# A change to a kernel

A Trainium2 kernel in Tile. Each change is traced through the code before it is run; then its result is given, and at the end why.

## The inputs

From the reference program:

~~~python
kernel_name = 'mk_gnn_resnorm_d1_gnn_r8_718a2d'
~~~

The reference program's inputs, by name, type and shape:

~~~text
x: float32 [6250, 64]
src: int32 [206250]
dst: int32 [206250]
edge_attr_64: float32 [206250, 64]
L0_gnn_Wq: float32 [3, 64, 64]
L0_gnn_bq: float32 [3, 64]
L0_gnn_Wk: float32 [3, 64, 64]
L0_gnn_bk: float32 [3, 64]
L0_gnn_Wv: float32 [3, 64, 64]
L0_gnn_bv: float32 [3, 64]
L0_gnn_We: float32 [3, 64, 64]
L0_gnn_Ws: float32 [3, 64, 64]
L0_gnn_bs: float32 [3, 64]
L0_gnn_ln_gamma: float32 [2, 64]
L0_gnn_ln_beta: float32 [2, 64]
~~~

## The kernel

This version passes the check below. Parts that the changes do not touch are left out, as marked.

~~~python
from collections import deque
from contextlib import ExitStack
from functools import partial
import concourse.bass as bass
import concourse.tile as tile
from concourse import mybir
from concourse.bass import ds
from concourse.masks import make_identity
from concourse._compat import with_exitstack
F32 = mybir.dt.float32
I32 = mybir.dt.int32
BF16 = mybir.dt.bfloat16
# ... lines 13 to 28 left out
BITS = 5
FAR = 2.0**100
GS = 4
# ... lines 32 to 45 left out
NQ = NW * KB
# ... lines 47 to 74 left out
):
    nc = tc.nc
    N = out.shape[0]
    NB = x.shape[0] // P
    NC = dst.shape[0]
    GS = 4
# ... lines 81 to 85 left out
    psum = ctx.enter_context(tc.tile_pool(name="psum", bufs=2, space=bass.MemoryType.PSUM))
# ... lines 87 to 127 left out
    with tc.tile_pool(name="plan", bufs=1) as plan:
# ... lines 129 to 161 left out
        nc.vector.tensor_tensor(span[:, 2:3], span[:, 1:2], span[:, 0:1], ALU.subtract)
# ... lines 163 to 181 left out
        if NB > 1:
            nc.vector.tensor_tensor(shift[:, 1:], shift[:, 1:], end[:, : NB - 1], ALU.subtract)
            nc.vector.tensor_tensor(step[:, : NB - 1], shift[:, 1:], shift[:, : NB - 1], ALU.subtract)
# ... lines 185 to 209 left out
    def norm(pool, t, i):
# ... lines 211 to 214 left out
        nc.vector.tensor_tensor(t, t, stat.unsqueeze(2).to_broadcast([P, NB, D]), ALU.subtract)
# ... lines 216 to 224 left out
    for layer in range(L):
        table = dram.tile([NB * P, 2 * D], F32, name=f"table{layer}")
        with tc.tile_pool(name=f"node{layer}", bufs=2) as work:
# ... lines 228 to 231 left out
                xT = work.tile([D, GS * P], F32, name="xT")
# ... lines 233 to 259 left out
        with tc.tile_pool(name=f"ahead{layer}", bufs=1) as ahead, tc.tile_pool(name=f"edge{layer}", bufs=2) as work:
# ... lines 261 to 282 left out
            def attend(pipe, iv, loaded):
# ... lines 284 to 294 left out
                nc.scalar.copy(q, qq[:, ds(b * P, P)])
# ... lines 296 to 299 left out
                nc.scalar.copy(featT, pt)
# ... lines 301 to 339 left out
        with tc.tile_pool(name=f"post{layer}", bufs=2) as work:
# ... lines 341 to 343 left out
            for g, n in groups:
# ... lines 345 to 355 left out
                nc.scalar.copy(wT[:, : n * P], pt[:, : n * P])
# ... lines 357 to 370 left out
    with tc.tile_pool(name="end", bufs=1) as work:
# ... lines 372 to 375 left out
        nc.vector.tensor_tensor(y, y, top.unsqueeze(2).to_broadcast([P, NB, D]), ALU.subtract)
# ... lines 377 to 381 left out
        nc.vector.tensor_tensor(y, y, lse.unsqueeze(2).to_broadcast([P, NB, D]), ALU.subtract)
# ... lines 383 to 409 left out
):
    nc = tc.nc
    N = out.shape[0]
    NB = x.shape[0] // P
    tiles = dst.shape[0] * T
# ... lines 415 to 430 left out
    for g, n in groups:
        f = min(1.0, (g + n) * P / N)
        slack = 1.0 + 6.0 * (NC * CR * f * (1.0 - f)) ** 0.5 / CR
        done.append(min(NC, int(-(-f * NC // 1) + slack)))
# ... lines 435 to 446 left out
    inputs = ctx.enter_context(tc.tile_pool(name="inputs", bufs=1))
# ... lines 448 to 454 left out
    nodes = ctx.enter_context(tc.tile_pool(name="nodes", bufs=2))
    early = ctx.enter_context(ExitStack())
    sorts = early.enter_context(tc.tile_pool(name="sorts", bufs=2))
    psum = [early.enter_context(tc.tile_pool(name="psum0", bufs=1, space=bass.MemoryType.PSUM))]
    stock = [early.enter_context(tc.tile_pool(name="picks0", bufs=2))]
# ... lines 460 to 467 left out
    HB = NQ // 2
    parts = [inputs.tile([P, 2, HB, D], F32R, name="parts")]
# ... lines 470 to 510 left out
    def fetch(layer, k):
# ... lines 512 to 524 left out
        if not placed(layer, k):
            n = m * size(k)
            here = (
# ... lines 528 to 531 left out
            for i in range(0, n, HT) if k < NT else (0,):
# ... lines 533 to 535 left out
                nc.sync.dma_start(here[:, i : i + t], ea[e0 : e0 + t * P].rearrange(order, p=P))
# ... lines 537 to 572 left out
        pending.extend((layer, k, c) for c in range(batches[k][1]))
    def release(layer, upto, copy=nc.vector.tensor_copy):
        while pending and pending[0][0] == layer and pending[0][1] * LB + pending[0][2] < upto:
            layer, k, c = pending.pop(0)
# ... lines 577 to 579 left out
            copy(gate[:, :n], index[:, i : i + n])
# ... lines 581 to 612 left out
    def relay(j0, j1):
        turned = work.tile([P, LB, CE], F32, name="featT", bufs=2).rearrange("p c e -> p (c e)")
        fresh = given[:, j0:j1]
        nc.scalar.copy(fresh, fresh.bitcast(I32))
        blocks = [(j, min(P, j1 - j)) for j in range(j0, j1, P)]
        for i in range(0, len(blocks), 4):
# ... lines 619 to 623 left out
            for a, b, n in ([(0, len(some), P)] if n == P else [(0, len(some) - 1, P), (len(some) - 1, len(some), n)]):
                if a < b:
                    nc.scalar.copy(turned[:n, (i + a) * P : (i + b) * P], pt[:n, a * P : b * P])
# ... lines 627 to 637 left out
    def relaid(h0, n, at):
# ... lines 639 to 645 left out
        nc.scalar.copy(
# ... lines 647 to 650 left out
    def relay_rest():
# ... lines 652 to 654 left out
        for i, here in enumerate(waits):
            if i + 1 < len(waits):
                next(waits[i + 1])
            for _ in here:
# ... lines 659 to 707 left out
    def locate(k, m):
        half = HE // 4 if k else P
        for i in range(CE // half):
# ... lines 711 to 721 left out
            for b in reversed(range(BITS)):
                here = start[:, at] if b == BITS - 1 else place
                nc.vector.tensor_scalar(bits[:m, b, :], here[:m], 2.0**b, None, ALU.is_ge)
                if b:
                    nc.vector.scalar_tensor_tensor(place[:m], bits[:m, b, :], -(2.0**b), here[:m], ALU.mult, ALU.add)
# ... lines 727 to 744 left out
    for j in range(LB):
        here = strip(j)
        for at in (j * (BITS + 1), P + j * W):
            nc.vector.tensor_copy(code[here, at : at + BITS + 1], bit[here, :])
        nc.vector.tensor_scalar(
            code[here, P + j * W + BITS : P + j * W + BITS + 1], bit[here, BITS:], float(BITS + 1), None, ALU.add
# ... lines 751 to 781 left out
    for k in range(NK):
        n = min(P, NC - k * P)
        nc.vector.tensor_scalar(level[:n, k : k + 1], dsts[k][:n, 0:1], lag[:n], None, ALU.subtract)
# ... lines 785 to 795 left out
    nc.vector.tensor_tensor(
# ... lines 797 to 799 left out
        ALU.subtract,
# ... lines 801 to 811 left out
    def mask_out(k):
        n = min(P, NC - k * P)
        nc.vector.tensor_scalar(
            start[:n, k * CE : (k + 1) * CE], dsts[k][:n], float(N), lows[:n, k : k + 1], ALU.min, ALU.subtract
        )
    eq = const.tile([D, L, P], F32, name="eq")
    be = const.tile([P, L], F32, name="be")
# ... lines 819 to 908 left out
        at = [ident[:, i::W] for i in range(ROW_K + 1)]
# ... lines 910 to 921 left out
    def mark(g):
# ... lines 923 to 936 left out
        by = "p (h i) -> p h i"
# ... lines 938 to 946 left out
        nc.scalar.copy(misc[:, ROW_B - 1], whole_b)
        yield from pause(2)
        nc.vector.tensor_scalar(whole_t, whole_b, 171, None, ALU.mult)
        nc.scalar.copy(misc[:, ROW_P - 1], whole_p)
# ... lines 951 to 977 left out
        while n_half > 1:
# ... lines 979 to 992 left out
        nc.scalar.copy(wide, el)
# ... lines 994 to 1004 left out
        nc.vector.tensor_tensor(
            pos.rearrange(by, i=HT), spot.unsqueeze(1).to_broadcast([P, H, HT]), taken, ALU.subtract
# ... lines 1007 to 1034 left out
        if len(marks) == NG:
            vacant.append(True)
# ... lines 1037 to 1039 left out
    class Part:
# ... lines 1041 to 1049 left out
        def prepare(self, stage):
            def upper(whole):
                return whole.bitcast(BF16)[:, :, 1::2]
            if stage == 0:
                self.rest = sorts.tile([P, 2, HT * D], F32, name="rest", bufs=2)
                nc.vector.tensor_tensor(self.rest, self.raw, upper(self.raw), ALU.subtract)
            elif stage == 1:
                end = sorts.tile([P, 2, HT * D], BF16, name="end", bufs=2)
                nc.vector.tensor_tensor(end, self.rest, upper(self.rest), ALU.subtract)
                self.thirds = upper(self.raw), upper(self.rest), end
    class Move:
        def __init__(self, k, n):
# ... lines 1062 to 1065 left out
            self.parts = [Part(self, h, i) for h in range(2) for i in range(2)]
        def impress(self):
# ... lines 1068 to 1070 left out
            nc.scalar.copy(self.stamp[:, :, :BITS], misc[:, :BITS, spots].rearrange("p r c -> p c r"))
            nc.scalar.copy(
# ... lines 1073 to 1079 left out
        def products(self, h, i):
# ... lines 1081 to 1092 left out
            for t in range(HT):
                for part in range(3):
                    for j in range(2):
                        nc.tensor.matmul(
                            px[j * D : (j + 1) * D, :HE],
                            self.parts[2 * h + i].thirds[part][:, j, t * D : (t + 1) * D],
# ... lines 1099 to 1102 left out
        def drain(self, h, i):
# ... lines 1104 to 1107 left out
            if i:
                if not h:
                    self.to = sorts.tile([P, CE], BF16, name="to", bufs=1)
                nc.scalar.copy(halves(self.to), spread(self.pm))
            if not h:
                self.eT[i] = sorts.tile([P, CE], F32, name="eT")
            nc.scalar.copy(halves(self.eT[i]), spread(self.px))
            if h:
                nc.scalar.dma_start(eaS[self.k, :, :, i].rearrange("j d e -> (j d) e"), self.eT[i])
        def across(self, i, h):
# ... lines 1118 to 1122 left out
            if placed(0, self.k):
                eN = filled[self.k][:, 2 * i * TC * D : 2 * (i + 1) * TC * D]
                here = eN.rearrange("p (j t d) -> p t j d", j=2, d=D)[:, there]
            else:
                eN = sorts.tile([P, HE], F32, name="turned", bufs=3)
                here = eN.rearrange("p (j t d) -> p t j d", j=2, d=D)
            nc.scalar.copy(here, pn[:, :HE].rearrange("p (t j d) -> p t j d", j=2, d=D))
# ... lines 1130 to 1146 left out
        def index(self):
# ... lines 1148 to 1168 left out
            nc.scalar.copy(key.rearrange("c t e -> c (t e)"), pk.rearrange("c t q e -> c (t q e)"))
# ... lines 1170 to 1178 left out
                if ACROSS[h, i, t] == (1, 1):
                    crossed.add(self.k)
    opened = []
    ACROSS = {(0, 0, 0): (0, 0), (0, 0, 1): (0, 1), (0, 1, 0): (1, 0), (0, 1, 1): (1, 1)}
    def sorter():
        ks = list(range(U0, NT))
        for k, at in enumerate(LATER):
            ks.insert(at, k)
        assert U0 == len(LATER) and LATER[0]
        moves = [Move(k, n) for n, k in enumerate(ks)]
        marked = []
        for move in moves:
            g = move.c0 // GC
            if g not in [a for a, _ in marked]:
                marked.append((g, move))
        todo = [part for move in moves for part in move.parts]
        steps = [(part, t) for part in todo for t in range(HT)]
        for part in todo[:4]:
            part.load()
        tools()
        yield
        for idle in mark(marked.pop(0)[0]):
            if not idle:
                yield
        for stage in range(2):
            todo[0].prepare(stage)
        moves[0].impress()
        def hit(s, j):
            part, t = steps[s]
            part.move.hit(part.h, 2 * part.i + j, t)
        for s in range(2):
            for j in range(2):
                hit(s, j)
        opened.append(True)
        yield
        marking = iter(())
        for n, move in enumerate(moves):
            if marked and (n + AHEAD >= len(moves) or marked[0][1] in moves[: n + AHEAD + 1]):
                for _ in marking:
                    pass
                marking = mark(marked.pop(0)[0])
            for s in range(n * 4 * HT, (n + 1) * 4 * HT):
                part, t = steps[s]
                if part is move.parts[3] and not t and n + 1 < len(moves):
                    for _ in marking if moves[n + 1].c0 // GC not in marks else ():
                        pass
                    moves[n + 1].impress()
                for j in range(2):
                    if s + 2 < len(steps):
                        hit(s + 2, j)
                    weave()
                    if not j or n < 2:
                        next(marking, None)
                if t == 1:
                    move.products(part.h, part.i)
                if n:
                    moves[n - 1].put(part.h, part.i, t)
                if t == 1:
                    move.drain(part.h, part.i)
                q = s // HT
                if q + 1 < len(todo):
                    todo[q + 1].prepare(t)
                    weave()
                if t == 1 and q and q + 3 < len(todo):
                    todo[q + 3].load()
                next(marking, None)
                yield
        for part in moves[-1].parts:
            for t in range(HT):
                moves[-1].put(part.h, part.i, t)
        opened.append(True)
        yield
        least = small.tile([1, 1], F32, name="least", bufs=1)
        nc.vector.tensor_reduce(least, few, AX.X, ALU.min)
        nc.vector.tensor_scalar(least, least, float(NW * QUOTA), None, ALU.is_lt)
        nc.vector.tensor_tensor(worst, worst, least, ALU.max)
        nc.vector.tensor_copy(irregular, worst)
    woven = deque()
    def weave(n=1):
        while n and woven:
# ... lines 1259 to 1271 stand in the diff
        for w in range(0, HB // GS, 2):
            ys = [nodes.tile([P, GS, D], F32, name="y") for _ in range(2)]
            for i, y in enumerate(ys):
                nc.sync.dma_start(y, blocks_of(0, w + i))
            yield
            for i, y in enumerate(ys):
                split(w + i, y)
# ... lines 1279 to 1289 stand in the diff
            lacking.pop(0)
            y = start[:, w % SLOTS * GS * D :][:, : GS * D].rearrange("p (j d) -> p j d", d=D)
            nc.sync.dma_start(y, blocks_of(layer, w))
            held.append((w, y))
    class Picker:
        def __init__(self, layer):
            self.layer = layer
            self.wide = LB if layer else 2
            self.plan = {k: (below(layer, k), picked(layer, k)) for k in range(len(batches)) if picked(layer, k)}
            self.span = 2 if layer else 1
            self.todo = [
                (k, range(t, min(t + self.span, most)))
                for k, (low, most) in self.plan.items()
                for t in range(low, most, self.span)
            ]
            self.free = list(range(2))
            self.hots = {}
            self.which = {}
            self.stage = {}
            self.quarter = 0
            self.late = []
            self.ended = []
            self.ready = set(keys)
        def aim(self):
            while self.free and self.todo and (self.layer, self.todo[0][0]) in self.ready:
                k, those = self.todo.pop(0)
                if k not in self.which:
                    m = NP * LB
                    which = small.tile([P, m, KB], F32, name="which", bufs=2)
                    nc.vector.tensor_tensor(
                        which,
                        kbs[:, k].rearrange("p v c -> p (v c)").unsqueeze(2).to_broadcast([P, m, KB]),
                        four.unsqueeze(1).to_broadcast([P, m, KB]),
                        ALU.is_equal,
                    )
                    self.which[k] = which.rearrange("p (t r) b -> p t r b", t=NP)
                at = self.free.pop(0)
                n = len(those) * LB * P
                hot = stock[0].tile([P, self.span * LB * P], F32R, name=f"hot{at}", bufs=1)
                first = (those[0] - self.plan[k][0]) * LB * P
                nc.vector.tensor_scalar(
                    hot[:, :n], keys[self.layer, k][:, first : first + n], count, None, ALU.is_equal
                )
                for i, t in enumerate(those):
                    self.hots[k, t] = at, hot[:, i * LB * P :][:, : LB * P], t == those[-1]
        def evacuate(self):
            if not self.late:
                return
            k, t, r0, px, which = self.late.pop()
            low, most = self.plan[k]
            found = self.stage[k][:, t - low, r0 : r0 + self.wide]
            which = which[:, t, r0 : r0 + self.wide]
            def choose(b):
                if not b:
                    nc.vector.tensor_copy(found, px[:, :, 0])
                    return
                nc.vector.copy_predicated(
                    found,
                    which[:, :, b].bitcast(I32).unsqueeze(2).to_broadcast([P, self.wide, D]),
                    px[:, :, b],
                )
                if b == KB - 1 and t + 1 == most and r0 + self.wide == LB:
                    self.ended.append(k)
            woven.extend((k, partial(choose, b)) for b in range(KB))
            if self.layer or len(opened) > 1:
                weave(KB)
        def flush(self, k):
            self.evacuate()
            weave(len(woven))
            while self.ended:
                self.settle(self.ended.pop(0))
        def settle(self, k):
            if whole(self.layer, k):
                return
            low, most = self.plan[k]
            for q in range(LB):
                there = slice(q * W, (q + 1) * W)
                for t in range(low, most):
                    nc.scalar.copy(
                        inner[self.layer, k][there, t].rearrange("p (a b) d -> p a b d", a=2),
                        turned_by(self.stage[k][there, t - low], q),
                    )
        def hand(self, k):
            most = picked(self.layer, k)
            for q in range(LB):
                there = slice(q * W, (q + 1) * W)
                copy = nc.vector.tensor_copy if self.layer and q < 2 else nc.scalar.copy
                copy(
# ... lines 1378 to 1385 left out
        def batch(self, k):
            for i, (t, r0) in enumerate(self.picks(k)):
# ... lines 1388 to 1395 left out
                for v in range(self.wide):
                    r = t * WT + r0 + v
                    those = parts[r // (NW // 2)]
# ... lines 1399 to 1407 left out
                if r0 + self.wide == LB:
                    del self.hots[k, t]
                    if ended:
                        self.free.append(at)
                self.late.append((k, t, r0, px, self.which[k]))
# ... lines 1413 to 1416 left out
            self.which.pop(k, None)
# ... lines 1418 to 1430 left out
            elif g // GS < L:
                widen(g // GS)
            yield
        for k in range(1, NK):
            mask_out(k)
            yield
        yield from locate(NK - 1, NC - (NK - 1) * P)
    def project(layer, g, n, y):
        pt = ps("a")
        for j in range(n):
            nc.tensor.transpose(pt[:D, j * P : (j + 1) * P], y[:, j, :], ident)
        xT = nodes.tile([D, GS * P], F32, name="xT", bufs=1)
        nc.vector.tensor_copy(xT[:, : n * P], pt[:D, : n * P])
        yield
        pe = ps("a")
        nc.tensor.matmul(pe[:, : n * P], eq[:, layer, :], xT[:, : n * P], start=True, stop=True)
        qs = nodes.tile([P, GS * P], F32, name="qs", bufs=1)
        nc.scalar.activation(qs[:, : n * P], pe[:, : n * P], AF.Identity, bias=be[:, layer : layer + 1])
        if layer:
            yield
        nc.sync.dma_start(qq[layer][:, g * P : (g + n) * P], qs[:, : n * P])
        yield
        pk = ps("node")[:, : n * (D + 1)].rearrange("p (j c) -> p j c", j=n)
        for j in range(n):
            nc.tensor.matmul(pk[:, j, :], xT[:, j * P : (j + 1) * P], ws[:, layer, :], start=True, stop=True)
        skip = nodes.tile([P, GS, D + 1], F32, name="skip", bufs=1)[:, :n]
        nc.vector.tensor_tensor(skip, pk, sb[:, layer : layer + 1, :].to_broadcast([P, n, D + 1]), ALU.add)
        yield
        nc.sync.dma_start(skS[layer][:, g : g + n, :], skip)
    def begin(g, n):
        y = entered.get(g)
        if y is None:
            y = rows_of(g, n)
            yield
        yield from project(0, g, n, y)
    def norm(t, n, i, more=False):
        stat = small.tile([P, GS, nc.vector.BN_STATS_DIM], F32, name="stat")
        mv = small.tile([P, GS, nc.vector.BN_AGGR_DIM], F32, name="mv")
        for j in range(n):
            nc.vector.bn_stats(out=stat[:, j, :], in_=t[:, j, :])
        weave()
        for j in range(n):
            nc.vector.bn_aggr(out=mv[:, j, :], in_=stat[:, j, :])
        dev = small.tile([P, GS], F32, name="dev")[:, :n]
        nc.scalar.activation(dev, mv[:, :n, 1], AF.Sqrt, bias=eps)
        if more:
            nc.scalar.preload_act_table(AF.Exp)
        yield
        nc.vector.reciprocal(dev, dev)
        for j in range(n):
            nc.vector.tensor_scalar(
                t[:, j, :], t[:, j, :], mv[:, j, 0:1], dev[:, j : j + 1], ALU.subtract, ALU.mult
            )
        if i is not None:
            for k, op in ((0, ALU.mult), (1, ALU.add)):
                weave()
                nc.vector.tensor_tensor(t, t, gb[:, i, k : k + 1, :].to_broadcast([P, n, D]), op)
    def finish(layer, g, n):
        at_end = g + n == NB
        sk = nodes.tile([P, GS, D + 1], F32, name="sk", bufs=1)[:, :n]
        nc.sync.dma_start(sk, skS[layer][:, g : g + n, :])
        xr = rows_of(g, n) if layer == L - 1 else None
        both = nodes.tile([P, 2, GS, R], F32, name="both", bufs=1)
        for h in range(2):
            nc.sync.dma_start(
                both[:, h, :n, :],
                tables[h][g * P : (g + n) * P, :].rearrange("(j p) c -> p j c", p=P),
            )
        yield
        if not at_end and g + 2 * GS > NB:
            for _ in range(3):
                yield
        mm = small.tile([P, 2, GS], F32, name="mm")[:, :, :n]
        qb = sk[:, :, D].unsqueeze(1).to_broadcast([P, 2, n])
        nc.vector.tensor_tensor(mm, qb, both[:, :, :n, P], ALU.subtract)
        weave()
        top = small.tile([P, GS], F32, name="top")[:, :n]
        nc.vector.tensor_tensor(top, mm[:, 0], mm[:, 1], ALU.max)
        weave()
        nc.vector.tensor_tensor(mm, mm, top.unsqueeze(1).to_broadcast([P, 2, n]), ALU.subtract)
# ... lines 1511 to 1517 stand in the diff
        )
        weave()
        nc.vector.tensor_tensor(w[:, 0, :n], w[:, 0, :n], w[:, 1, :n], ALU.add)
        yield
        pt = ps("a")
        for j in range(n):
            nc.tensor.transpose(pt[:, j * P : (j + 1) * P], w[:, 0, j, :], ident)
        wT = nodes.tile([P, GS * P], F32, name="wT", bufs=1)
        nc.scalar.copy(wT[:, : n * P], pt[:, : n * P])
        el = small.tile([P, 2, GS], F32, name="el")[:, :, :n]
        nc.vector.tensor_tensor(el, mm, both[:, :, :n, P + 1], ALU.mult)
        inv = small.tile([P, GS], F32, name="inv")
        has = small.tile([P, GS], F32, name="has")[:, :n]
        weave()
        nc.vector.tensor_tensor(has, el[:, 0], el[:, 1], ALU.add)
        weave()
        nc.vector.tensor_scalar(inv[:, :n], has, 1.0e-30, None, ALU.max)
        weave()
        nc.vector.reciprocal(inv[:, :n], inv[:, :n])
        weave()
        nc.vector.tensor_tensor(has, has, inv[:, :n], ALU.mult)
        y = nodes.tile([P, GS, D], F32, name="y")[:, :n]
        nc.vector.tensor_tensor(
            y,
            bvb[:, layer : layer + 1, :].to_broadcast([P, n, D]),
            has.unsqueeze(2).to_broadcast([P, n, D]),
            ALU.mult,
        )
        nc.vector.tensor_tensor(y, y, sk[:, :, :D], ALU.add)
        yield
        po = ps("node")[:, : n * D].rearrange("p (j d) -> p j d", d=D)
        for j in range(n):
            nc.tensor.matmul(po[:, j, :], wT[:, j * P : (j + 1) * P], ve[:, layer, :], start=True, stop=True)
        for j in range(n):
            nc.vector.scalar_tensor_tensor(
                y[:, j, :], po[:, j, :], inv[:, j : j + 1], y[:, j, :], ALU.mult, ALU.add
            )
        weave()
        nc.vector.tensor_scalar(y, y, 0.0, None, ALU.max)
        weave()
        if layer < L - 1:
            yield from norm(y, n, layer, not at_end and g + 2 * GS > NB)
            if not at_end:
                yield
            nc.sync.dma_start(
                xts[layer + 1][g * P : (g + n) * P, :].rearrange("(j p) d -> p j d", p=P), y
# ... lines 1564 to 1569 stand in the diff
        nc.vector.tensor_reduce(top, y, AX.X, ALU.max)
        nc.vector.tensor_tensor(y, y, top.unsqueeze(2).to_broadcast([P, n, D]), ALU.subtract)
        ex = stock[0].tile([P, GS, D], F32, name="ex", bufs=1)[:, :n]
        nc.scalar.activation(ex, y, AF.Exp)
        if at_end:
            nc.scalar.preload_act_table(AF.Ln)
        nc.vector.tensor_tensor(y, y, xr, ALU.add)
        yield
        lse = small.tile([P, GS], F32, name="lse")
        nc.vector.tensor_reduce(lse[:, :n], ex, AX.X, ALU.add)
        nc.scalar.activation(lse[:, :n], lse[:, :n], AF.Ln)
        if at_end:
            nc.scalar.preload_act_table(AF.Sqrt)
        yield
        for j in range(n):
            nc.vector.tensor_scalar(y[:, j, :], y[:, j, :], lse[:, j : j + 1], None, ALU.subtract)
        yield from norm(y, n, None, not at_end and g + 2 * GS > NB)
        full = min(n, N // P - g)
        if full:
            nc.sync.dma_start(out[g * P : (g + full) * P, :].rearrange("(j p) d -> p j d", p=P), y[:, :full])
        if full < n:
            nc.sync.dma_start(out[(g + full) * P :, :], y[: N - (g + full) * P, full, :])
    active = []
    ending = []
    written = set()
    def advance(those=None):
        those = active if those is None else those
        for g in list(those):
            if next(g, those) is those:
                those.remove(g)
    class Unit:
        def __init__(self, layer, c, m):
            self.layer, self.c, self.m = layer, c, m
            self.rows = m * W
            self.k = c // LB
            self.tiles = size(self.k)
            self.cols = self.tiles * P
            cut = min(HT, self.tiles // 2) * P
            self.halves = [slice(0, cut), slice(cut, self.cols)]
            self.q = ahead.tile([P, REACH], F32, name="q")
            self.placed = placed(layer, self.k)
            self.plain = not layer and not self.placed
        def shade(self):
            if self.placed:
                self.mask = tos.tile([P, CE], BF16, name="shade")
                nc.sync.dma_start(self.mask, maskS[self.k])
        def cover(self):
            n = self.m * (BITS + 1)
            self.mask = tos.tile([P, CE], BF16, name="shade")
            to = self.mask
            nc.sync.dma_start(to[:n, :], places[self.c : self.c + self.m].rearrange("c b e -> (c b) e"))
        def uncode(self):
            n = self.m * (BITS + 1)
            to = self.mask
            for cols in self.halves:
                w = cols.stop - cols.start
                pc = ps("a")
                nc.tensor.matmul(pc[: self.rows, :w], codeT[:n, : self.rows], to[:n, cols], start=True, stop=True)
                nc.scalar.copy(self.mask[: self.rows, cols], pc[: self.rows, :w])
        def ask(self):
            n = REACH if self.m > 1 else W
            self.b = nc.values_load(
                base[0:1, self.k : self.k + 1],
                engines=(ENG.SP,),
                min_val=0,
                max_val=NB * P,
                skip_runtime_bounds_check_because="the least of a unit's nodes, NB*128 at most",
            )
            nc.sync.dma_start(self.q[:, :n], qq[self.layer][:, ds(self.b, n)])
        def across(self):
            if not self.placed:
                self.cover()
            assert self.layer or not self.placed or self.k in moved
            self.turned = work.tile([P, LB, CE], F32, name="featT", bufs=2)
            if not self.plain:
                self.edges(True)
            self.jobs = self.plan()
        def edges(self, back):
            if self.m > 1:
                kept = eaS[self.k].rearrange("j d i e -> d j (i e)")
                here = self.turned[D:].rearrange("d (j i) e -> d j (i e)", j=2)
            else:
                kept = eaS[self.k, 0, :, 0, : self.cols]
                here = self.turned[D:, 0, : self.cols]
            if back:
                nc.sync.dma_start(here, kept)
            else:
                nc.sync.dma_start(kept, here)
        def plan(self):
# ... lines 1659 to 1662 left out
            if low == 2:
                jobs.append(partial(self.mixed, range(2), range(2)))
# ... lines 1665 to 1667 left out
        def plainly(self, j):
            batch = loaded[self.layer, self.k]
            for cols in self.halves:
# ... lines 1671 to 1675 left out
                nc.scalar.copy(self.turned[:, slot(j), cols], pt[:, :w])
        def pair(self, t):
# ... lines 1678 to 1685 left out
            for h in range(min(2, self.m)):
                nc.scalar.copy(
# ... lines 1688 to 1690 left out
        def mixed(self, sides, those):
# ... lines 1692 to 1699 left out
            for a, i in enumerate(sides):
                for h in range(2):
                    here = self.turned[:D, slot(2 * i + h)]
                    nc.scalar.copy(
                        bass.AP(
                            here.tensor,
                            here.offset,
                            [
                                here.ap[0],
# ... lines 1709 to 1813 left out
        def weights(self, h):
# ... lines 1815 to 1826 left out
            nc.scalar.copy(self.probT[:, t0 : t0 + m, :n], p_t[:, :, :n])
        def turned_weights(self):
# ... lines 1829 to 1835 left out
            if sizes[0] == sizes[1]:
                nc.scalar.copy(
                    self.probT[:, : self.tiles, :n].rearrange("p (h t) n -> p h t n", h=2), p_t[:, :, : sizes[0], :n]
                )
            else:
                for h, m in enumerate(sizes):
                    nc.scalar.copy(self.probT[:, h * sizes[0] :][:, :m, :n], p_t[:, h, :m, :n])
        def sums(self):
# ... lines 1844 to 1853 left out
            nc.scalar.copy(self.part[: self.rows, :P], p_g[: self.rows, :])
# ... lines 1855 to 1891 left out
    while not opened:
# ... lines 1893 to 1902 left out
    waiting = [begin(g, n) for g, n in groups[2:]]
    chunks = {}
    NU = len(units)
    def ask(layer, u):
        if u < NU:
# ... lines 1908 to 1910 left out
    def serve():
        while rooms:
            layer, k = rooms[0]
            if k < NU:
                if not (layer, k) in loaded:
                    fetch(layer, k)
                if not layer and placed(0, k) and k not in moved:
                    return
                await_turn(layer, k)
            elif layer + 1 < L and k - NU < FB:
                if not layer and k - NU not in crossed:
                    return
                fetch(layer + 1, k - NU)
            rooms.pop(0)
    def room(layer, k):
        rooms.append((layer, k))
        serve()
    def move(n):
        for _ in range(n):
            next(sorting, None)
            serve()
    keys = {}
    def decode(layer, k):
        low = LB * below(layer, k)
        n = LB * picked(layer, k) - low if k < NT else 0
        if n and (layer, k) not in keys and (layer or k in moved):
            room = LB * PICKS[layer] * P
            keys[layer, k] = stock[0].tile([P, room], mybir.dt.uint8, name="keys")
            nc.sync.dma_start(
                keys[layer, k][:, : n * P],
                keyS[k].rearrange("t c e -> (t c e)")[low * P : (low + n) * P].partition_broadcast(P),
            )
    class Line:
        def __init__(self, layer):
            self.layer = layer
            self.todo = list(zip(done, groups))
            self.stored = self.summed = 0
            self.halved = -1
        def sums(self, u):
            if u < 0:
                return
            chunks[self.layer, u].sums()
            self.summed = u + 1
        def refill(self, u):
            if u >= 0:
                room(self.layer, u + FB)
        def weights(self, u, h):
            if u >= 0:
                chunks[self.layer, u].weights(h)
        def products(self, u, h):
            if u >= 0 and not (h and chunks[self.layer, u].joined()):
                chunks[self.layer, u].scores(h)
        def most(self, u, h):
            if u >= 0:
                chunks[self.layer, u].most(h)
        def powers(self, u):
            if u >= 0:
                chunks[self.layer, u].powers()
        def scores(self, u, h):
            self.products(u, h)
            self.most(u, h)
            if h or chunks[self.layer, u].joined():
                if h and chunks[self.layer, u].joined():
                    return
                self.powers(u)
        def begun(self):
            for u in range(self.stored, self.summed):
                chunks[self.layer, u].store(0)
                self.halved = u
        def store(self):
            for u in range(self.stored, self.summed):
                chunks[self.layer, u].store(1 if self.halved == u else None)
                self.stored = u + 1
            ended = sum(units[self.stored - 1]) if self.stored else 0
            while self.todo and self.todo[0][0] <= ended:
                ending.append(finish(self.layer, *self.todo.pop(0)[1]))
    def step(n=1):
        for _ in range(n):
            advance()
    current = [0]
    def close_up(n=1):
# ... lines 1992 to 1998 stand in the diff
    chunks[0, 0].shade()
    serve()
    for layer in range(L):
        emptied.clear()
        line = Line(layer)
        def free(u, j):
            lead = 2 * LB if not layer else min(2 * LB, LB + u)
            release(layer, u * LB + j + (0 if not layer else 1) + lead, nc.scalar.copy)
        if not layer:
            picker = Picker(layer)
        for u in range(NU - 2):
            this = chunks[layer, u]
            picking = picker.batch(u + 1)
            n = len(picker.picks(u + 1))
            pace = 0 if layer else 4 if u < SPREAD else 3
            if layer:
                this.turn(0)
            if layer:
                line.products(u - 1, 0)
            line.sums(u - 2)
            if not layer:
                line.products(u - 1, 0)
            if waiting:
                active.append(waiting.pop(0))
            for j in range(LB):
                picker.quarter = j
                if j == 2 and not layer:
                    line.weights(u - 1, 0)
                if j == 1 and layer:
                    line.powers(u - 1)
                if j == 2 and layer:
                    line.weights(u - 1, 0)
                if j or not layer:
                    this.turn(j)
                if j == 0:
                    line.refill(u - 2)
                free(u, j)
                if j == 0 and layer:
                    line.most(u - 1, 0)
                if j == 1:
                    line.begun()
                a, b = -(-n * j // LB), -(-n * (j + 1) // LB)
                if layer:
                    for i in range(b - a):
                        next(picking, None)
                if j == 2:
                    close_up()
                else:
                    step()
                if not layer:
                    move(1)
                    if j == 1 and placed(0, u + 1):
                        line.most(u - 1, 1)
                        line.powers(u - 1)
                    move(pace - pace // 2 - 1)
                    if j == 0:
                        line.most(u - 1, 0)
                    for _ in range(b - a):
                        next(picking, None)
                    move(pace // 2)
                    picker.evacuate()
                if j == 0:
                    if not layer:
                        line.products(u - 1, 1)
                        if not placed(0, u + 1):
                            line.most(u - 1, 1)
                            line.powers(u - 1)
                    ask(layer, u + 1)
                    if not placed(layer, u + 1):
                        chunks[layer, u + 1].across()
                if j == 2:
                    if not layer:
                        line.weights(u - 1, 1)
                    if not this.placed:
                        this.uncode()
                    decode(layer, u + 2)
                    if placed(layer, u + 1):
                        chunks[layer, u + 1].across()
                        chunks[layer, u + 1].shade()
# ... lines 2078 to 2084 stand in the diff
            if picker.plan.get(u + 1) and not whole(layer, u + 1):
                picker.flush(u + 1)
            picker.ready.update(keys)
            picker.aim()
            for k in range(u + 2, u + 4):
                decode(layer, k)
        picker.flush(None)
        more = layer + 1 < L
        for _ in sorting:
            pass
        serve()
# ... lines 2096 to 2102 stand in the diff
                early.close()
                psum.append(ctx.enter_context(tc.tile_pool(name="psum", bufs=1, space=bass.MemoryType.PSUM)))
                bank_of.update({"g": "a", "node": "a"})
                stock[0] = ctx.enter_context(tc.tile_pool(name="picks", bufs=2))
                parts.append(stock[0].tile([P, 2, HB, D], F32R, name="parts", bufs=1))
            decode(layer + 1, 0)
            decode(layer + 1, 1)
        u = NU - 2
        full = chunks[layer, u]
        line.sums(u - 2)
        line.refill(u - 2)
        line.scores(u - 1, 0)
        full.turn(0)
        free(u, 0)
        line.scores(u - 1, 1)
        ask(layer, u + 1)
        last = chunks[layer, u + 1]
        last.across()
        last.shade()
        close_up()
        full.turn(1)
        free(u, 1)
        line.store()
        line.weights(u - 1, 0)
        close_up()
        full.turn(2)
        free(u, 2)
        line.weights(u - 1, 1)
        full.turn(3)
        free(u, 3)
        free(u, 4)
        assert not pending
        if more:
            gather_early(layer + 1, 0)
        close_up()
        line.scores(u, 0)
        line.scores(u, 1)
        line.sums(u - 1)
        line.store()
        line.refill(u - 1)
        if more:
            gather_early(layer + 1, 1)
        close_up()
        last.turn(0)
        last.uncode()
        line.weights(u, 0)
        line.weights(u, 1)
        close_up()
        line.scores(u + 1, 0)
        line.scores(u + 1, 1)
        line.sums(u)
        line.store()
        close_up()
        line.weights(u + 1, 0)
        line.weights(u + 1, 1)
        close_up()
        line.sums(u + 1)
        line.store()
        close_up()
        line.refill(u)
        line.refill(u + 1)
        if more:
            gather_early(layer + 1, 2)
            picker = Picker(layer + 1)
            picker.aim()
            decode(layer + 1, 2)
            ask(layer + 1, 0)
            chunks[layer + 1, 0].across()
            chunks[layer + 1, 0].shade()
        while active or len(ending) > 1:
            close_up()
        while ending and (not more or (layer, groups[-1][0]) not in written):
            close_up()
        if more:
            assert all((layer, g) in written for g, n in groups)
            for k in range(FB):
                if (layer + 1, k) not in loaded:
                    fetch(layer + 1, k)
                if k:
# ... lines 2182 to 2188 stand in the diff
            picker.flush(None)
def kernel_body(tc: tile.TileContext, *args):
    nc = tc.nc
    with tc.tile_pool(name="flag", bufs=1) as pool:
        irregular = pool.tile([1, 1], I32, name="irregular")
        with tc.manual_schedule(engines={ENG.PE, ENG.DVE, ENG.Activation, ENG.SP, ENG.Pool}):
            main_path(tc, *args, irregular)
        flag = nc.values_load(irregular[0:1, 0:1], min_val=0, max_val=1, skip_runtime_bounds_check_because="a comparison")
        with tc.If(flag > 0):
            general_path(tc, *args)
_W = ["Wq", "bq", "Wk", "bk", "Wv", "bv", "We", "Ws", "bs", "ln_gamma", "ln_beta"]
def kernel(**inputs):
    import numpy as np
    import concourse.bacc as bacc
    from concourse.bass_utils import run_bass_kernel_spmd
    x, src, dst, ea = (np.asarray(inputs[n]) for n in ("x", "src", "dst", "edge_attr_64"))
    N, E = x.shape[0], src.shape[0]
    NP, NC = -(-N // P) * P, -(-E // CH)
    EP = NC * CH
    arrays = {
        "x": np.concatenate([x, np.zeros((NP - N, D), x.dtype)]),
        "src": np.ascontiguousarray(
            np.concatenate([src, np.zeros(EP - E, src.dtype)]).reshape(NC, T, P).transpose(2, 0, 1).reshape(P, NC * T)
        ),
        "dst": np.concatenate([dst, np.full(EP - E, NP, dst.dtype)]).reshape(NC, CH),
        "ea": np.concatenate([ea, np.zeros((EP - E, D), ea.dtype)]).reshape(NC, CH, D),
    }
    for n in _W:
        arrays[n] = np.ascontiguousarray(inputs[f"L0_gnn_{n}"])
    arrays = {f"in_{n}": a for n, a in arrays.items()}
    nc = bacc.Bacc("TRN2", target_bir_lowering=False, num_devices=1)
    args = [nc.dram_tensor(n, a.shape, mybir.dt.from_np(a.dtype), kind="ExternalInput").ap() for n, a in arrays.items()]
    args.append(nc.dram_tensor("out_0", (N, D), F32, kind="ExternalOutput").ap())
    with tile.TileContext(nc) as tc:
        kernel_body(tc, *args)
    r = run_bass_kernel_spmd(nc, [arrays], core_ids=[0])
    return r.results[0]["out_0"]
~~~

## The check

Each version is built for the chip and then run in the instruction-level simulator with its race detector on. The run must end, and the outputs must be finite and agree with the reference within bounds. A version can fail by a data race, a semaphore race, a deadlock, NaN or inf, wrong values, a read of memory that it has not written, or a refusal by the build. The simulator fills memory that was never written with NaN and refuses most reads of bytes that still belong to an earlier tile. Tile gives a tile its slot at its first write; tiles of one tag take their slots in the order in which the code first writes them, while other ready work may be reordered; a deadlock over slots is found when the kernel is built. The race detector takes semaphore waits and drains, with what follows from them, as order. Queue order serves between TensorE's matmuls and transposes, except in the row-tile case below; on another engine it does not order a compute instruction's write after an earlier compute instruction's read, whatever the distance. It also counts as data races, when nothing orders them, two engines on one PSUM bank and 32-partition quadrant, reads included; two matmuls from different row tiles of one tiling mode into one bank and quadrant; and two Pool instructions in which different Q7 cores both read or both write the same 16 partitions, the cores being counted from each operand's start partition. A wait on an engine's compute instruction covers its earlier compute instructions. Most reads of SBUF or PSUM bytes last written under another tensor's name are refused, padding included.

## Change 1, to the kernel above

~~~diff
--- before.py
+++ after.py
@@ -1259,13 +1259,20 @@
             woven.popleft()[1]()
             n -= 1
     held = []
+    casts = []
     lacking = []
     vacant = []
     emptied = []
+    def part_of(w):
+        return parts[w // (HB // GS)][:, :, w % (HB // GS) * GS :][:, :, :GS]
+    def cast(w, y):
+        nc.scalar.copy(part_of(w)[:, 0], y)
+    def rest_of(w, y):
+        here = part_of(w)
+        nc.vector.tensor_tensor(here[:, 1], y, here[:, 0], ALU.subtract)
     def split(w, y):
-        here = parts[w // (HB // GS)][:, :, w % (HB // GS) * GS :][:, :, :GS]
-        nc.scalar.copy(here[:, 0], y)
-        nc.vector.tensor_tensor(here[:, 1], y, here[:, 0], ALU.subtract)
+        cast(w, y)
+        rest_of(w, y)
     def blocks_of(layer, w):
         return xts[layer][w * GS * P : (w + 1) * GS * P, :].rearrange("(j p) d -> p j d", p=P)
     def divide():
@@ -1279,11 +1286,14 @@
             yield
     SLOTS = NK * CE // (GS * D)
     def reload(layer):
+        hold(layer)
+        if casts:
+            rest_of(*casts.pop())
         if held:
-            split(*held.pop(0))
-        hold(layer)
+            casts.append(held.pop(0))
+            cast(*casts[0])
     def hold(layer):
-        if not lacking or len(held) == SLOTS:
+        if not lacking or len(held) + len(casts) == SLOTS:
             return
         w = lacking[0]
         if all((layer - 1, g) in written for g, _ in groups if g * P < (w + 1) * GS * P):
@@ -1511,7 +1521,8 @@
         nc.scalar.activation(mm, mm, AF.Exp)
         if at_end and layer < L - 1:
             nc.scalar.preload_act_table(AF.Sqrt)
-        yield
+        if not at_end:
+            yield
         w = both[:, :, :, :P]
         nc.vector.tensor_tensor(
             w[:, :, :n], w[:, :, :n], mm.unsqueeze(3).to_broadcast([P, 2, n, P]), ALU.mult
@@ -1564,6 +1575,8 @@
             )
             written.add((layer, g))
             yield
+            if at_end:
+                yield
             yield from project(layer + 1, g, n, y)
             return
         top = small.tile([P, GS], F32, name="high")[:, :n]
@@ -1992,7 +2005,7 @@
         step(n)
         for _ in range(n):
             advance(ending)
-        if emptied and (lacking or held):
+        if emptied and (lacking or held or casts):
             reload(current[0] + 1)
     ask(0, 0)
     chunks[0, 0].across()
@@ -2078,7 +2091,7 @@
                 if j == 3:
                     line.store()
                     if u >= NU - 2 - SLOTS and layer + 1 < L and vacant:
-                        if u == NU - 2 - SLOTS or not lacking and not held:
+                        if u == NU - 2 - SLOTS or not lacking and not held and not casts:
                             lacking.extend(range(NQ // GS))
                         hold(layer + 1)
             assert next(picking, None) is None
@@ -2096,7 +2109,7 @@
         assert not picker.todo and not picker.hots
         if more:
             current[0] = layer
-            if not lacking and not held:
+            if not lacking and not held and not casts:
                 lacking.extend(range(NQ // GS))
             emptied.append(True)
             if not layer:
@@ -2182,7 +2195,7 @@
                     await_turn(layer + 1, k)
                 else:
                     gather_all(layer + 1, k)
-            while ending or lacking or held:
+            while ending or lacking or held or casts:
                 close_up()
             for _ in picker.batch(0):
                 pass
~~~

### Trace

1. Diff, in order.
   - `split` is cut into `cast` (ScalarE copy into half 0 of `parts`) and `rest_of` (VectorE subtract into half 1). New Python list `casts`; no new tile, tag, bank or semaphore.
   - `reload` runs `hold` first, then `rest_of` of the block cast last time, then `cast` of the next one. `hold` counts `casts` towards `SLOTS` (slots in `start`).
   - `finish`: the yield between the Exp and the `w` product is dropped for the last group. For layers below L-1 a yield is added after `written.add`, before `project`.
   - `close_up`, the strip loop, the layer tail and the final `while` also test `casts`.

2. Helper bodies. `part_of(w)` gives the same view that `split` built, `parts[w // (HB // GS)]` with GS columns. `split` still calls `cast` then `rest_of`, so `divide`, which calls `split(w + i, y)`, emits the same two instructions. Operands, dtypes and engines are those of the old pair: an SBUF copy on ScalarE, and an SBUF two-input subtract on VectorE. All start at partition 0, so the quadrants agree.

3. Does a split pair lose its order? `rest_of` reads `here[:, 0]`, which ScalarE wrote one `close_up` earlier, and `y`, which the DMA wrote. Both are tile accesses issued earlier in program order, so the RAW edges are tracked and semaphores generated. Distance between the instructions does not remove those edges.

4. Could `hold`, now issued before `rest_of`, overwrite a `start` slot that the pending block still needs? `y = start[:, w % SLOTS * GS * D :]`. Blocks are taken from `lacking` in order 0, 1, 2, ..., and leave `held`, then `casts`, in that order. Outstanding blocks are thus consecutive, ending at w-1, and `len(held) + len(casts) < SLOTS` when a DMA is issued. The nearest block with the same slot is w - SLOTS, outside that range, so its `rest_of` has already been issued. The DMA then waits on earlier-issued ScalarE and VectorE reads of that slot. With the old test (held alone) w - SLOTS could have been in `casts`; the new count shuts that out.

5. Trips of `reload`, taking SLOTS = 2 for illustration with held = [0, 1].
   - Trip 1: 2 == SLOTS, `hold` returns; casts is empty; block 0 is cast. held = [1], casts = [0].
   - Trip 2: 1+1 == 2, `hold` returns; rest of 0; cast 1. held = [], casts = [1].
   - Trip 3: one outstanding, block 2 is loaded into slot 0, whose readers were issued in trips 1 and 2; rest of 1; cast 2.
   - Last: lacking and held are empty; casts = [last]; its rest is issued and everything empties.
   With SLOTS = 1 the trips alternate and still progress. `casts` never exceeds one entry, since it is popped before the append, so `casts[0]` is the entry just moved.

6. Could the loop leave a half unwritten? `while ending or lacking or held or casts: close_up()` precedes `picker.batch(0)`, and `close_up` calls `reload` while `casts` is non-empty. Both halves are therefore issued before the next layer's products in `batch(0)`. The `lacking.extend` tests now refuse to restart while a cast is pending, and before `emptied` is set `casts` is empty, so they behave as before there.

7. Last group's schedule. Let its finish start at step d. Old: d+1 score differences and Exp; d+2 product; d+3 transposes and `wT`; d+4 output matmuls and norm start; d+5 norm end, DMA, `written`; d+6 `project`. New: d+1 Exp and product; d+2 `wT`; d+3 norm start; d+4 `written`; d+5 the extra yield; d+6 `project`. The `project` tags `xT`, `qs` and `skip` keep their place for the layers that project.

8. Does the middle, one step earlier, overtake the previous group's use of a one-slot tag in the manual order? Suppose the previous group starts at 0 and has the three extra yields: it computes at 4, products at 5, transposes and last reads of `sk`/`both` at 6, reads `wT` at 7, ends norm at 8. In the passing order the last group's first VectorE work at d+1 needs its `sk`, which needs release of the earlier `sk` at step 6. So d+1 >= 6. Then the new `wT` write at d+2 >= 7 lies after the read at 7, because `advance` walks `ending` in order. The new norm start d+3 >= 8 lies after the norm end at 8. Without the extra yields the counts shift down by three (release at 3, `wT` read at 4, norm end at 5) and hold likewise.

9. Tag `y` of `nodes`, two slots: the last group's `y` now comes at d+2 >= 7, and needs the group before the previous one to be past its `project` transposes. That group has no extra delay; counted from its own start these come at step 7, and it started no later than step 0. It precedes in the list, so this closes.

10. Final layer: `ex` has one slot. The previous group writes it at 7 and reads it at 8 (4 and 5 undelayed). The last group's `ex` is now at d+3 >= 8, again after it in the list. The table preload for Ln or Sqrt moves with its neighbours; the Exp instruction before it stays first.

11. `written` one step earlier: it still follows the `xts` DMA in program order, so `hold`'s DMA of those rows has a tracked producer. The loop `while ending and (... not in written)` exits with `project` unfinished, as it did before, and the later `while ending` finishes it. `fetch` and `gather_all` come in between; their bodies are partly left out, and the assert on `written` holds.

12. `mm` and `w` on the merged step: the VectorE product reads `mm` after a ScalarE Exp, a tracked cross-engine edge; only a stall is added.

13. Weighing. The riskiest access is the early `hold` DMA into `start` ahead of the pending subtract; `len(held) + len(casts) == SLOTS` closes it. The next is slot order in the last `finish`, which steps 8 to 10 close on the printed lines, with the `small` pool's depth unseen. The forecast is a pass.

Verdict before the run: it passes the check (chance of passing: 86 in 100).

### Result

The version passed the check.

## Why change 1 passed

A near version deadlocked:

~~~text
DeadlockException: Deadlock detected!
Tile xT_33363 (needed by I-33364, InstTensorCopy from kernel.py::1453) is waiting for a slot of tag 'xT' (without tag= or offset=, a tile's tag is its name) of pool 'nodes' (bufs=1); all of that tag's slots are held by xT_33345.
If the tiles on a line above must be live at the same time, raise bufs= for their tag or give some of them another tag.
  line 2233, in kernel: with tile.TileContext(nc) as tc:
~~~

From that version to this one:

~~~diff
--- before.py
+++ after.py
@@ -1576,4 +1576,6 @@
             written.add((layer, g))
             yield
+            if at_end:
+                yield
             yield from project(layer + 1, g, n, y)
             return
~~~

The easiest place to break was the one-slot tag `xT` of pool `nodes`. Dropping the yield after the Exp moves the last group's `finish` one step earlier. By count, a group's `project` copies `xT` at one step and last reads it in the `pk` matmuls three steps later, since the next layer's `if layer:` adds a yield.

With the last group starting at step d, the passing kernel reached `project` at d+6. This version merges Exp and product at d+1, sets `written` at d+4, and the added `if at_end:` / `yield` puts `project` back at d+6. The near version lacks only that pair, so `project` falls at d+5. Its message has `xT_33363`, needed by `InstTensorCopy`, waiting on the single slot held by `xT_33345`. The holder is likely the preceding group's tile: its release waits for that group's `pk` matmuls on TensorE. The wait becomes a cycle if the last group's `pe` matmul, which reads the new `xT`, is issued ahead of those `pk` matmuls under `manual_schedule`; entering `project` one step earlier moves that `pe` matmul one step earlier too.

The message shows the wait for the slot; the rule read from the code is that, with `bufs=1`, the older tile's last reader must not stand, in its engine's order, behind an instruction that needs the new tile. The `casts` rotation is a separate risk, closed by `len(held) + len(casts) == SLOTS`.

On a chip. No chip run of this version is shown, and a pass in the simulator leaves that open.

The trace in hindsight. The forecast was right. Step 7 decided it: it recounted `project` at d+6 before and after the change and concluded that `xT`, `qs` and `skip` "keep their place". The near version shows that d+5 fails.

Step 13 is false where slot order in the last `finish` is said to be what "steps 8 to 10 close": those treat `sk`, `both`, `wT`, `y` and `ex`; `xT` is closed by step 7 alone. No step counted the three steps from the `xT` copy to the `pk` matmuls.

The counts in steps 7 to 10 recompute. Step 11 rests partly on bodies left out, and step 13 admits the unseen depth of `small`. The pass settles both doubts for the check.

To carry over. When a yield is removed from one interleaved generator under a manual schedule, recount for every one-slot tag the step of the first instruction that needs the new tile, on the engine of the older tile's last reader, against the step of that last read, including the sub-generator entered later.
